# A change to a kernel

A Trainium2 kernel in Tile for eight cores. Each change is traced through the code before it is run; then its result is given, and at the end why.

## The inputs

From the reference program:

~~~python
kernel_name = 'mk_vit_tower_cls_d1_tok_img1024_r4_0a2d14'
~~~

The reference program's inputs, by name, type and shape, before any split over the cores:

~~~text
x: bfloat16 [64, 3, 96, 96]
cls_tok: bfloat16 [1, 1, 256]
L0_tok_W: bfloat16 [256, 768]
L0_tok_b: bfloat16 [256]
L0_attn_W_key: bfloat16 [256, 256]
L0_attn_W_query: bfloat16 [256, 256]
L0_attn_W_value: bfloat16 [256, 256]
L0_attn_W_proj: bfloat16 [256, 256]
L0_ffn_weight: bfloat16 [256, 256]
L0_ffn_bias: bfloat16 [256]
~~~

## The kernel

This version passes the check below.

~~~python
import contextlib
import ml_dtypes
import numpy as np
from concourse import bass_isa
import concourse.tile as tile
from concourse import mybir
from concourse import replica_groups as rg
F32 = mybir.dt.float32
BF16 = mybir.dt.bfloat16
OP = mybir.AluOpType
ACT = mybir.ActivationFunctionType
AX = mybir.AxisListType
REDMAX = bass_isa.ReduceOp.max
GROUPS = [list(range(8))]
T = 37
NT = 8 * T
H = NT // 2
SIZES = (72, 112, 112)
START = (0, 72, 184)
U = 112
def input_shard_spec():
    return {"x": (("core_a", "core_b", "hbm"), None, None, None)}
def _consts():
    import jax.numpy as jnp
    d = 128
    w = jnp.power(10000.0 * jnp.ones(d, dtype=jnp.float32), 2.0 * jnp.arange(d, dtype=jnp.float32) / d)
    pos = np.asarray(jnp.stack([jnp.sin(w), jnp.cos(w)], axis=1).reshape(-1), dtype=np.float32)
    pos = np.concatenate([pos - pos.mean(), pos.mean(keepdims=True)])
    hi = pos.astype(ml_dtypes.bfloat16)
    lo = (pos - hi.astype(np.float32)).astype(ml_dtypes.bfloat16)
    cls = (np.arange(NT) % T) == 0
    ind = np.stack([~cls / 256.0, cls / 256.0, ~cls * 1.0, ~cls * 1.0]).astype(ml_dtypes.bfloat16)
    return np.stack([hi, lo]), ind
def _peer(arm):
    me = arm.logical
    root = rg.logical_to_physical_core_id(me - me % 8, arm.node_id_4)
    peer = rg.CoreAddress.from_physical(root)
    mask = rg.get_dma_mask_from_physical(arm.pa.phys, root)
    return peer.pnc, peer.rid, mask
def kernel(tc: tile.TileContext, ins: dict, outs: list) -> None:
    nc = tc.nc
    cpos, cind = _consts()
    cdram = (nc.inline_tensor(cpos, name="kpos"), nc.inline_tensor(cind, name="kind"))
    with tc.sbuf_pool(name="sb", bufs=1) as sb, tc.psum_pool(name="ps", bufs=1) as pool:
        n = [0]
        def ps(shape, dt, name, bank):
            n[0] += 1
            return pool.tile(shape, dt, name=f"{name}_{n[0]}", tag=f"{name}_{n[0]}", offset=2048 * bank)
        every = sb.tile([128, 32], F32, name="every")
        G = sb.tile([U, 7, 3, 256], BF16, name="G")
        every2 = sb.tile([128, 24], F32, name="every2")
        G2 = sb.tile([U, 8, 768], BF16, name="G2")
        with tc.manual_schedule(), contextlib.ExitStack() as stack:
            def collective():
                return stack.enter_context(tc.collective(replica_groups=GROUPS, shared_outs=[every[:], G[:], every2[:], G2[:]], sems=9))
            _main(tc, nc, ins, outs[0], cdram, sb, ps, every, G, every2, G2, collective)
def _main(tc, nc, ins, out, cdram, sb, ps, every, G, every2, G2, collective):
    v, s, g, pe, sy = nc.vector, nc.scalar, nc.gpsimd, nc.tensor, nc.sync
    x = ins["x"]
    W = sb.tile([128, 2, 768], BF16, name="W")
    xs = sb.tile([96, 3, 768], BF16, name="xs")
    def load_x(eng, c):
        eng.dma_start(out=xs[:, c, :], in_=x[:, c, :, :].rearrange("n h w -> n (h w)").rearrange("n (k f) -> n k f", f=768))
    def wtile(name):
        return sb.tile([128, 2, 256], BF16, name="t_" + name)
    wn = {}
    def load_w(eng, name):
        t = sb.tile([128, 2, 256], BF16, name="n_" + name)
        eng.dma_start(out=t[:], in_=ins[name][:, :].rearrange("(h p) c -> p h c", p=128))
        wn[name] = t
    s.preload_act_table_set("natural_log_exp_and_others")
    sy.dma_start(out=W[:], in_=ins["L0_tok_W"][:, :].rearrange("(h p) d -> p h d", p=128))
    load_x(s, 0)
    load_x(sy, 1)
    load_x(s, 2)
    wkT, wqT, wvT = wtile("wk"), wtile("wq"), wtile("wv")
    def load_t(eng, t, name):
        eng.dma_start_transpose(out=t[:], in_=ins[name][:, :])
    load_w(sy, "L0_ffn_weight")
    load_t(sy, wkT, "L0_attn_W_key")
    load_w(sy, "L0_attn_W_proj")
    load_t(sy, wqT, "L0_attn_W_query")
    load_t(sy, wvT, "L0_attn_W_value")
    ind = sb.tile([4, NT], BF16, name="ind")
    crow = sb.tile([4, 257], BF16, name="crow")
    s.dma_start(out=crow[2:4], in_=cdram[0][:, :])
    s.dma_start(out=ind[:], in_=cdram[1][:, :])
    warm = sb.tile([128, 128], BF16, name="warm")
    v.memset(warm[:], 0.0)
    identf = sb.tile([128, 128], F32, name="identf")
    v.memset(identf[:], 0.0)
    rb = sb.tile([2, 256], BF16, name="rb")
    mb = sb.tile([2, 256], BF16, name="mb")
    v.memset(mb[:], 1.0)
    g.dma_start(out=rb[0:1], in_=ins["L0_tok_b"][:].rearrange("(o c) -> o c", o=1))
    g.dma_start(out=rb[1:2], in_=ins["cls_tok"][0, :, :])
    g.affine_select(out=identf[:], in_=identf[:], pattern=[[1, 128]], compare_op=OP.not_equal, fill=1.0, base=0, channel_multiplier=-1)
    g.dma_start(out=mb[1:2], in_=ins["L0_ffn_bias"][:].rearrange("(o c) -> o c", o=1))
    pwarm = ps([128, 512], F32, "pwarm", 7)
    many = warm[:].rearrange("p (o c) -> p o c", o=1).to_broadcast([128, 4, 128])
    for k in range(13):
        pe.matmul(pwarm[:, 0:256], warm[:], many[:, 0:2], start=True, stop=True)
    cmat = sb.tile([128, 2, 256], BF16, name="cmat")
    v.memset(cmat[:], -1.0 / 256.0)
    ones = sb.tile([128, 128], BF16, name="ones")
    v.memset(ones[:], 1.0 / 256.0)
    ident = sb.tile([128, 128], BF16, name="ident")
    v.tensor_copy(out=ident[:], in_=identf[:])
    for kt in range(2):
        v.tensor_scalar(out=cmat[:, kt, kt * 128 : kt * 128 + 128], in0=identf[:], scalar1=-1.0 / 256.0, scalar2=None, op0=OP.add)
    par = sb.tile([128, 2], F32, name="par")
    for r in range(2):
        v.tensor_reduce(out=par[:, r : r + 1], in_=identf[:].rearrange("p (h r d) -> p r h d", r=2, d=16)[:, r], axis=AX.XY, op=OP.add)
    epsc = sb.tile([128, 1], F32, name="epsc")
    sel = sb.tile([128, 2, 64], BF16, name="sel")
    mrow = sb.tile([128, 8, T], BF16, name="mrow")
    onesblk = sb.tile([128, 32], BF16, name="onesblk")
    vblk = sb.tile([128, 8, 8, 32], BF16, name="vblk")
    dT = sb.tile([128, 2, 300], BF16, name="dT")
    sq = sb.tile([128, 2, NT], BF16, name="sq")
    xn = [sb.tile([128, 2, H + 27], BF16, name=f"xn{i}") for i in range(2)]
    km = [sb.tile([128, 2, 4, 2, 64], BF16, name=f"km{i}") for i in range(2)]
    qT = [sb.tile([128, 2, H], BF16, name=f"qT{i}") for i in range(2)]
    OT = sb.tile([128, 300, 2], BF16, name="OT")
    mean = sb.tile([2, 300], BF16, name="mean")
    xq = sb.tile([128, 3, 2, U], BF16, name="xq")
    am = sb.tile([128, 4], F32, name="am")
    ob = sb.tile([U, 3, 256], BF16, name="ob")
    span = sb.tile([128, 6], F32, name="span")
    wa0 = sb.tile([128, 1], F32, name="wa0")
    wa = sb.tile([128, 4], F32, name="wa")
    g.memset(epsc[:], 1e-5)
    g.memset(mrow[:], 0.0)
    g.affine_select(out=mrow[0:64], in_=mrow[0:64], pattern=[[0, 8], [1, T]], compare_op=OP.is_ge, fill=-1e30, base=0, channel_multiplier=-1)
    g.tensor_copy(out=mrow[64:128], in_=mrow[0:64])
    def pool_rest():
        g.memset(am[:], -448.0 * 2**20)
        g.memset(am[0:U, 0:1], 1e-3)
        g.memset(span[:], 0.0)
        for r in range(2):
            g.tensor_copy(out=sel[0:64, r, :], in_=identf[0:64, 0:64])
            g.tensor_copy(out=sel[64:128, r, :], in_=identf[64:128, 64:128])
        g.partition_all_reduce(wa[:, 0:1], wa0[:], channels=128, reduce_op=REDMAX)
        for i in range(2):
            g.memset(xn[i][:, :, H:], 0.0)
            g.memset(km[i][:].rearrange("p h n r k -> p (h n r) k")[:, :, T:64], 0.0)
        g.memset(OT[:, NT:], 0.0)
        g.memset(vblk[:], 0.0)
        g.memset(onesblk[:], 0.0)
        g.memset(onesblk[0:64, 0:16], 2.0**-8)
        g.memset(onesblk[64:128, 16:32], 2.0**-8)
        g.memset(mean[:], 1.0)
        g.memset(ob[:], 0.0)
    xr = sb.tile([96, 3, 6, 128], BF16, name="xr")
    xT = sb.tile([128, 3, 6, 96], BF16, name="xT")
    wT = sb.tile([128, 6, 256], BF16, name="wT")
    Wv = W[:].rearrange("p h (a k c) -> p h c a k", a=2, c=3)
    def copy(eng, dst, src):
        eng.copy(out=dst, in_=src) if eng is s else eng.tensor_copy(out=dst, in_=src)
    def reorder(c):
        v.tensor_copy(
            out=xr[:, c].rearrange("p w (h q) -> p w h q", h=8),
            in_=xs[:, c, :].rearrange("p (h w q) -> p w h q", h=8, w=6),
        )
    def xprep(c, eng):
        px = ps([128, 6, 96], BF16, "px", 4 + c)
        for w in range(6):
            pe.transpose(out=px[:, w, :], in_=xr[:, c, w], identity=ident[0:96, 0:96])
        copy(eng, xT[:, c], px[:])
    wpm = sb.tile([128, 8], BF16, name="wpm")
    nm = sb.tile([128, 6], F32, name="nm")
    def wmeans():
        p = ps([128, 6], F32, "pcw", 0)
        for q in range(6):
            for kt in range(2):
                pe.matmul(p[:, q : q + 1], Wv[:, kt, q // 2, q % 2, :], ones[:, 0:1], start=(kt == 0), stop=(kt == 1))
        return p
    pws = {}
    def wprep(c):
        pw = ps([128, 2, 256], BF16, "pw", 1 + c)
        for a in range(2):
            for kt in range(2):
                pe.transpose(out=pw[:, a, kt * 128 : kt * 128 + 128], in_=Wv[:, kt, c, a, :], identity=ident[:])
        pws[c] = pw
    def wcopy(q, eng):
        if eng is s:
            s.activation(out=wT[:, q, :], in_=pws[q // 2][:, q % 2], func=ACT.Identity, bias=nm[:, q : q + 1])
        else:
            v.tensor_scalar(out=wT[:, q, :], in0=pws[q // 2][:, q % 2], scalar1=nm[:, q : q + 1], scalar2=None, op0=OP.add)
    def tpose(t, name, bank):
        p = ps([128, 2, 256], BF16, "p_" + name, bank)
        for kt in range(2):
            for hf in range(2):
                pe.transpose(out=p[:, kt, hf * 128 : hf * 128 + 128], in_=t[:, hf, kt * 128 : kt * 128 + 128], identity=ident[:])
        return p
    wpc = wtile("wpc")
    wn_f = wn["L0_ffn_weight"]
    msum = sb.tile([2, 1], F32, name="msum")
    def patch(c, dst, lhs, nh, first=False, parts=(0, 1)):
        for a in parts:
            q = 2 * c + a
            rhs = xT[:, c].rearrange("p w (nh a) -> p a nh w", a=2)[:, a, nh]
            for k, (d, l) in enumerate(zip(dst, lhs(q))):
                pe.matmul(d, l, rhs, start=(first and a == 0 and k == 0), stop=(q == 5), skip_group_check=True)
    def inner(p):
        return p.rearrange("p (n t) -> p n t", t=T)[:, :, 1:T]
    pcw = wmeans()
    reorder(0)
    wprep(0)
    v.tensor_scalar(out=nm[:], in0=pcw[:], scalar1=-1.0, scalar2=None, op0=OP.mult)
    v.tensor_copy(out=wpm[:, 2:8], in_=pcw[:])
    wcopy(0, s)
    wcopy(1, s)
    reorder(1)
    reorder(2)
    xprep(0, v)
    wprep(1)
    wcopy(2, s)
    wcopy(3, s)
    v.tensor_reduce(out=msum[:], in_=rb[:], axis=AX.X, op=OP.add)
    xprep(1, v)
    v.tensor_scalar(out=crow[0:2, 0:256], in0=rb[:], scalar1=256.0, scalar2=msum[:], op0=OP.mult, op1=OP.subtract)
    v.tensor_copy(out=crow[0:2, 256:257], in_=msum[:])
    wprep(2)
    wcopy(4, s)
    wcopy(5, s)
    xprep(2, v)
    v.tensor_reduce(out=wa0[:], in_=wn_f[:], axis=AX.XY, op=OP.max, apply_absolute_value=True)
    v.tensor_scalar(out=wa0[:], in0=wa0[:], scalar1=1.0, scalar2=None, op0=OP.max)
    pool_rest()
    cc = collective()
    wp = wn["L0_attn_W_proj"]
    cut = (slice(0, H), slice(H, NT))
    rs = sb.tile([128, NT], F32, name="rs")
    pd = [ps([128, 2, 256], F32, "pd", i) for i in range(2)]
    def patch_d(c, i, parts=(0, 1)):
        dst = [inner(pd[i][:, hf, 0:H]) for hf in range(2)]
        patch(c, dst, lambda q: [wT[:, q, hf * 128 : hf * 128 + 128] for hf in range(2)], slice(24 * i, 24 * i + 24), c == 0, parts)
    def rows(dst, lhs, c, first):
        pe.matmul(dst, lhs, ind[:, c], start=first, stop=False, skip_group_check=True)
    def rows_d(i):
        for hf in range(2):
            rows(pd[i][:, hf, 0:H], crow[:, hf * 128 : hf * 128 + 128], cut[i], False)
    pvar = {}
    def square1(i):
        if i == 0:
            s.activation(out=sq[:, :, cut[i]], in_=pd[i][:, :, 0:H], func=ACT.Square)
        else:
            v.tensor_tensor(out=sq[:, :, cut[i]], in0=dT[:, :, cut[i]], in1=dT[:, :, cut[i]], op=OP.mult)
    def variance(i, bank):
        pvar[i] = ps([128, 256], F32, "pvar", bank)
        for kt in range(2):
            pe.matmul(pvar[i][:, 0:H], ones[:], sq[:, kt, cut[i]], start=(kt == 0), stop=(kt == 1))
    def rstd(i):
        s.activation(out=rs[:, cut[i]], in_=pvar[i][:, 0:H], func=ACT.Ln, bias=epsc[:])
        s.activation(out=rs[:, cut[i]], in_=rs[:, cut[i]], func=ACT.Exp, scale=-0.5)
    def rowsave(i, eng):
        copy(eng, dT[:, :, cut[i]], pd[i][:, :, 0:H])
    def normal(i):
        c = cut[i]
        v.tensor_tensor(out=xn[i][:, :, 0:H], in0=dT[:, :, c], in1=rs[:, c].rearrange("p (o c) -> p o c", o=1).to_broadcast([128, 2, H]), op=OP.mult)
    def qk(w, i, name, bank):
        p = ps([128, 2, H], F32, name, bank)
        for hf in range(2):
            for kt in range(2):
                pe.matmul(p[:, hf, :], w[:, kt, hf * 128 : hf * 128 + 128], xn[i][:, kt, 0:H], start=(kt == 0), stop=(kt == 1))
        return p
    def kevac(p, i, r, eng):
        src = p[:].rearrange("p h (n t) -> p h n t", t=T)
        dst = km[i][:, :, :, r, 0:T]
        m = par[:, r : r + 1]
        if eng is s:
            s.activation(out=dst, in_=src, func=ACT.Copy, scale=m)
        else:
            v.tensor_scalar(out=dst, in0=src, scalar1=m, scalar2=None, op0=OP.mult)
    def qevac(p, i):
        v.tensor_copy(out=qT[i][:], in_=p[:])
    pv = {}
    def vmat(i, banks, n0, n1):
        if n0 == 0:
            pv[i] = [ps([128, 4, 128], F32, "pv", bank) for bank in banks]
        for n, r in [(n, r) for n in range(n0, n1) for r in range(2)] if len(banks) == 1 else [(n, r) for r in range(2) for n in range(n0, n1)]:
            for kt in range(2):
                pe.matmul(pv[i][r % len(banks)][64 * r : 64 * r + 64, n, :], xn[i][:, kt, n * T : n * T + 64], wvT[:, kt].rearrange("p (h r d) -> p r h d", r=2, d=16)[:, r], start=(kt == 0), stop=(kt == 1), skip_group_check=True)
    def vevac(i, r, eng):
        rows = slice(64 * r, 64 * r + 64)
        dst = vblk[rows, 4 * i : 4 * i + 4, :, 16 * r : 16 * r + 16].rearrange("p n h d -> p (n h) d")
        copy(eng, dst, pv[i][r % len(pv[i])][rows].rearrange("p n (h d) -> p (n h) d", d=16))
    E = [[sb.tile([128, 4, 2, 2, T], BF16, name=f"E{i}{b}") for b in range(2)] for i in range(2)]
    rec = sb.tile([128, 2, 4, 2, T], F32, name="rec")
    pS, pD, pO = {}, {}, {}
    def masks(i, b, bank):
        pS[i, b] = ps([128, 2, 512], F32, "pS", bank)
        for j in range(2):
            k = slice(64 * j, 64 * j + 64)
            pe.matmul(pS[i, b][:, j, 0:NT], sel[k].rearrange("p a k -> p (a k)"), mrow[k].rearrange("p a q -> p (a q)"), start=True, stop=False, skip_group_check=True)
    def scores(i):
        for n in range(4):
            for hf in range(2):
                for b in range(2):
                    for j in range(2):
                        r = slice(32 * (2 * b + j), 32 * (2 * b + j) + 32)
                        pe.matmul(
                            pS[i, b][:, j, (n * 2 + hf) * T : (n * 2 + hf) * T + T],
                            km[i][r, hf, n].rearrange("p r k -> p (r k)"), qT[i][r, hf, n * T : n * T + T],
                            start=False, stop=True, skip_group_check=True,
                        )
    def exps(i, b):
        s.activation(
            out=E[i][b][:].rearrange("p n j h q -> p j n (h q)"),
            in_=pS[i, b][:, :, 0:NT].rearrange("p j (n c) -> p j n c", n=4), func=ACT.Exp, scale=1.0 / 1024.0,
        )
    def denominators(i):
        for j in range(4):
            pe.matmul(pD[i][32 * j : 32 * j + 32, 0:NT], onesblk[:], E[i][j // 2][:, :, j % 2].rearrange("p n h q -> p n (h q)"), start=True, stop=True)
    def values(i):
        for n in range(4):
            for hf in range(2):
                for j in range(4):
                    pe.matmul(
                        pO[i][32 * j : 32 * j + 32, (n * 2 + hf) * T : (n * 2 + hf) * T + T],
                        vblk[:, 4 * i + n, 4 * hf + j, :], E[i][j // 2][:, n, j % 2, hf, :], start=True, stop=True,
                    )
    def rlog(i):
        s.activation(out=rec[:, i].rearrange("p n h q -> p (n h q)"), in_=pD[i][:, 0:NT], func=ACT.Ln)
    def rexp(i):
        r = rec[:, i].rearrange("p n h q -> p (n h q)")
        s.activation(out=r, in_=r, func=ACT.Exp, scale=-1.0, accum_out=span[:, 3 + i : 4 + i])
    def normalise(i, n0, n1):
        v.tensor_tensor(
            out=OT[:, i * H + n0 * T : i * H + n1 * T, :].rearrange("p (n q) h -> p n h q", q=T),
            in0=pO[i][:, 0:NT].rearrange("p (n h q) -> p n h q", n=4, h=2)[:, n0:n1], in1=rec[:, i, n0:n1], op=OP.mult,
        )
    R4, GRID = 1.0 + 2.0**-20, 1.5 * 2**14
    wq8 = sb.tile([128, 2, 256], F32, name="wq8")
    wn8 = sb.tile([128, 2, 256], BF16, name="wn8")
    wb = sb.tile([128, 2, 256], F32, name="wb")
    wr = sb.tile([128, 2, 256], F32, name="wr")
    tok = [slice(a, a + m) for a, m in zip(START, SIZES)]
    pd2 = [None] * 3
    def carry(u, bank):
        pd2[u] = ps([SIZES[u], 512], F32, "pd2", bank)
        for kt in range(2):
            pe.matmul(pd2[u][:, 0:256], dT[:, kt, tok[u]], cmat[:, kt, :], start=(kt == 0), stop=False)
    def project(u):
        for kt in range(2):
            pe.matmul(pd2[u][:, 0:256], OT[:, tok[u], kt], wpc[:, kt, :], start=False, stop=(kt == 1))
    def fill(k, bank, cols=512):
        p = ps([128, 512], F32, "pidle", bank)
        for _ in range(k):
            pe.matmul(p[:, 0 : cols // 128 * 128], warm[:], many[:, 0 : cols // 128], start=True, stop=True)
    pms = []
    def means_x(bank):
        pm = ps([1, 512], F32, "pm", bank)
        pms.append(pm)
        rows(pm[:, 0:NT], crow[:, 256:257], slice(0, NT), True)
        for c in range(3):
            patch(c, [inner(pm[:, 0:NT])], lambda q: [wpm[:, 2 + q : 3 + q]], slice(0, 48))
    def means_o():
        for kt in range(2):
            pe.matmul(pms[0][:, 0:NT], wpm[:, kt : kt + 1], OT[:, 0:NT, kt], start=False, stop=(kt == 1), skip_group_check=True)
    patch_d(0, 0)
    patch_d(0, 1)
    patch_d(1, 0)
    rows_d(0)
    patch_d(2, 0)
    rows_d(1)
    patch_d(1, 1)
    square1(0)
    rowsave(0, s)
    patch_d(2, 1, (0,))
    variance(0, 2)
    patch_d(2, 1, (1,))
    rowsave(1, v)
    square1(1)
    masks(0, 0, 6)
    pc = ps([128, 2, 256], F32, "pc", 0)
    for kt in range(2):
        for hf in range(2):
            pe.matmul(pc[:, kt, :], wp[:, hf, kt * 128 : kt * 128 + 128], cmat[:, hf, :], start=(hf == 0), stop=(hf == 1))
    variance(1, 3)
    pfb = ps([128, 4], F32, "pfb", 2)
    for kt in range(2):
        for hf in range(2):
            pe.matmul(pfb[:, kt : kt + 1], wp[:, hf, kt * 128 : kt * 128 + 128], ones[:, 0:1], start=(hf == 0), stop=(hf == 1))
    for i in range(2):
        rstd(i)
    normal(0)
    v.reciprocal(out=wa[:, 1:2], in_=wa[:, 0:1])
    v.tensor_scalar(out=wa[:, 3:4], in0=wa[:, 0:1], scalar1=2.0**20 / 448.0, scalar2=None, op0=OP.mult)
    def centred(kt):
        v.tensor_scalar(out=wpc[:, kt], in0=pc[:, kt], scalar1=2.0**-16, scalar2=None, op0=OP.mult)
    v.tensor_scalar(out=wpm[:, 0:2], in0=pfb[:, 0:2], scalar1=2.0**-16, scalar2=None, op0=OP.mult)
    v.tensor_scalar(out=wpc[:], in0=pc[:], scalar1=2.0**-16, scalar2=None, op0=OP.mult)
    normal(1)
    masks(0, 1, 4)
    pkA = qk(wkT, 0, "pk", 1)
    pqA = qk(wqT, 0, "pq", 3)
    kevac(pkA, 0, 0, s)
    kevac(pkA, 0, 1, s)
    qevac(pqA, 0)
    v.tensor_scalar(out=wb[:], in0=wn_f[:], scalar1=wa[:, 1:2], scalar2=448.0 * 2**20, op0=OP.mult, op1=OP.mult)
    vmat(0, (2,), 0, 3)
    pkB = []
    for hf, bank in enumerate((0, 1)):
        pkB.append(ps([128, H], F32, "pk", bank))
        for kt in range(2):
            pe.matmul(pkB[hf][:], wkT[:, kt, hf * 128 : hf * 128 + 128], xn[1][:, kt, 0:H], start=(kt == 0), stop=(kt == 1))
    for hf, eng in enumerate((s, v)):
        for r in range(2):
            p, dst = pkB[hf][:].rearrange("p (n t) -> p n t", t=T), km[1][:, hf, :, r, 0:T]
            if eng is s:
                s.activation(out=dst, in_=p, func=ACT.Copy, scale=par[:, r : r + 1])
            else:
                v.tensor_scalar(out=dst, in0=p, scalar1=par[:, r : r + 1], scalar2=None, op0=OP.mult)
    scores(0)
    pqB = qk(wqT, 1, "pq", 3)
    vmat(0, (2,), 3, 4)
    exps(0, 0)
    exps(0, 1)
    qevac(pqB, 1)
    masks(1, 0, 0)
    masks(1, 1, 6)
    scores(1)
    exps(1, 0)
    exps(1, 1)
    vevac(0, 0, v)
    vevac(0, 1, v)
    pD[0] = ps([128, 512], F32, "pD", 5)
    vmat(1, (3, 4), 0, 4)
    denominators(0)
    vevac(1, 0, v)
    vevac(1, 1, v)
    pO[0] = ps([128, 512], F32, "pO", 1)
    values(0)
    pD[1] = ps([128, 512], F32, "pD", 0)
    denominators(1)
    rlog(0)
    rlog(1)
    rexp(0)
    rexp(1)
    carry(0, 6)
    carry(1, 2)
    pO[1] = ps([128, 512], F32, "pO", 7)
    values(1)
    carry(2, 3)
    v.scalar_tensor_tensor(out=wr[:], in0=wb[:], scalar=R4, in1=wb[:], op0=OP.mult, op1=OP.subtract)
    normalise(0, 0, 4)
    normalise(1, 0, 2)
    normalise(1, 2, 4)
    v.tensor_scalar(out=wn8[:], in0=wr[:], scalar1=GRID, scalar2=GRID, op0=OP.add, op1=OP.subtract)
    project(0)
    project(1)
    project(2)
    pwf = tpose(wn8, "wf", 5)
    means_x(4)
    def square(u):
        s.activation(out=junk[0 : SIZES[u]], in_=pd2[u][:, 0:256], func=ACT.Square, accum_out=span[0 : SIZES[u], u : u + 1])
    def peak(u):
        v.tensor_reduce(out=am[0 : SIZES[u], u : u + 1], in_=pd2[u][:, 0:256], axis=AX.X, op=OP.max, apply_absolute_value=True)
    junk = sb.tile([U, 256], BF16, name="junk")
    for u in range(3):
        square(u)
        peak(u)
    v.tensor_reduce(out=span[:, 5:6], in_=span[:, 0:5], axis=AX.X, op=OP.add)
    r2 = sb.tile([U, 4, 3], F32, name="r2")
    def inverse(step):
        if step == 0:
            v.reciprocal(out=r2[:, 3], in_=am[0:U, 0:3])
            s.activation(out=r2[:, 0], in_=span[0:U, 0:3], func=ACT.Ln, scale=1.0 / 256.0, bias=epsc[0:U])
            s.activation(out=r2[:, 1], in_=r2[:, 0], func=ACT.Exp, scale=0.5)
            s.activation(out=r2[:, 2], in_=r2[:, 0], func=ACT.Exp, scale=-0.5)
        else:
            v.scalar_tensor_tensor(out=am[0:U, 0:3], in0=r2[:, 3], scalar=-448.0 * 2**20, in1=r2[:, 1], op0=OP.mult, op1=OP.mult)
    inverse(0)
    v.tensor_scalar(out=am[:, 3:4], in0=span[:, 5:6], scalar1=1e26, scalar2=0.5, op0=OP.is_lt, op1=OP.is_lt)
    inverse(1)
    mine = sb.tile([128, 4], F32, name="mine")
    g.partition_all_reduce(mine[:], am[:], channels=128, reduce_op=REDMAX)
    inc = cc.remote_dma_broadcast_einops(every[:], mine[:], remote_sem=cc.sems[0], repeat="R p f -> S p (R f)")
    cc.wait_inc(cc.sems[0], inc, acquire=[every[:]])
    xh = sb.tile([U, 3, 256], BF16, name="xh")
    pxh = [ps([128, 2, 512], BF16, "pxh", b) for b in (0, 1)]
    def restore(u):
        pe.matmul(pd2[u][:, 0:256], mean[:, tok[u]], mb[:], start=False, stop=True, skip_group_check=True)
    def hat(u):
        s.activation(out=xh[0 : SIZES[u], u], in_=pd2[u][:, 0:256], func=ACT.Copy, scale=r2[0 : SIZES[u], 2, u : u + 1])
    def flip(u):
        for hf in range(2):
            pe.transpose(out=pxh[u > 0][:, hf, max(u - 1, 0) * U : max(u - 1, 0) * U + SIZES[u]], in_=xh[0 : SIZES[u], u, hf * 128 : hf * 128 + 128], identity=ident[0 : SIZES[u], 0 : SIZES[u]])
    means_o()
    v.tensor_scalar(out=wq8[:], in0=pwf[:], scalar1=wa[:, 3:4], scalar2=None, op0=OP.mult)
    for u in range(3):
        hat(u)
        flip(u)
        fill(1, 7)
    copy(s, mean[0:1, 0:NT], pms.pop()[:, 0:NT])
    for u in range(3):
        restore(u)
    fill(2, 7, 416)
    xa = sb.tile([128, 4], F32, name="xa")
    qb = sb.tile([128, 3, 2, U], F32, name="qb")
    qr = sb.tile([128, 3, 2, U], F32, name="qr")
    wqs = sb.tile([128, 2, 256], BF16, name="wqs")
    def scales(src):
        v.tensor_reduce(out=xa[:, 0:1], in_=src, axis=AX.XY, op=OP.max)
        v.reciprocal(out=xa[:, 1:2], in_=xa[:, 0:1])
    def blow(u, eng):
        src = pxh[u > 0][:, :, max(u - 1, 0) * U : max(u - 1, 0) * U + SIZES[u]]
        if eng is s:
            s.activation(out=qb[:, u, :, 0 : SIZES[u]], in_=src, func=ACT.Copy, scale=xa[:, 0:1])
        else:
            v.tensor_scalar(out=qb[:, u, :, 0 : SIZES[u]], in0=src, scalar1=xa[:, 0:1], scalar2=None, op0=OP.mult)
    def grid(u):
        v.scalar_tensor_tensor(out=qr[:, u, :, 0 : SIZES[u]], in0=qb[:, u, :, 0 : SIZES[u]], scalar=R4, in1=qb[:, u, :, 0 : SIZES[u]], op0=OP.mult, op1=OP.subtract)
        v.tensor_scalar(out=xq[:, u, :, 0 : SIZES[u]], in0=qr[:, u, :, 0 : SIZES[u]], scalar1=GRID, scalar2=GRID, op0=OP.add, op1=OP.subtract)
    def ffn(u):
        for kt in range(2):
            pe.matmul(pd2[u][:, 0:256], xq[:, u, kt, 0 : SIZES[u]], wqs[:, kt, :], start=False, stop=(kt == 1), skip_group_check=True)
    def weigh():
        s.activation(out=wqs[:], in_=wq8[:], func=ACT.Copy, scale=xa[:, 1:2])
    redo = sb.tile([128, 1], mybir.dt.int32, name="redo")
    every4 = every[:].rearrange("p (r f) -> p r f", f=4)
    scales(every4[:, :, 0:3])
    blow(0, v)
    blow(1, s)
    weigh()
    blow(2, s)
    for u in range(3):
        grid(u)
        ffn(u)
    v.tensor_reduce(out=redo[:], in_=every4[:, :, 3], axis=AX.X, op=OP.max)
    copy(s, ob[0 : SIZES[0], 0], pd2[0][:, 0:256])
    copy(s, ob[0 : SIZES[1], 1], pd2[1][:, 0:256])
    copy(s, ob[0 : SIZES[2], 2], pd2[2][:, 0:256])
    of = out[:, :, :].rearrange("n t c -> (n t) c")
    og = of.rearrange("(r t) c -> r t c", t=NT)
    near, far = slice(0, 3), slice(3, 7)
    for arm in tc.SwitchCoreId(engines=[mybir.EngineType.Pool, mybir.EngineType.SP, mybir.EngineType.Activation]):
        r = arm.logical % 8
        if r == 0:
            def total(group):
                kps = [rg.logical_to_physical_core_id(arm.logical + k + 1, arm.node_id_4) for k in range(7)[group]]
                return sum(bin(rg.get_dma_mask_from_physical(kp, arm.pa.phys)).count("1") for kp in kps)
            def own(u, eng):
                eng.dma_start(out=of[tok[u], :], in_=ob[0 : SIZES[u], u])
            def others(u, group, eng):
                sem = cc.sems[1 + u if group is near else 6 + u]
                cc.wait_inc(sem, total(group), acquire=[G[0 : SIZES[u], group, u, :]])
                eng.dma_start(out=og[1:8, tok[u], :][group].rearrange("r p c -> p r c"), in_=G[0 : SIZES[u], group, u, :])
            for u in range(3):
                own(u, g)
            others(0, near, sy)
            others(0, far, sy)
            others(1, near, s)
            others(1, far, sy)
            others(2, near, s)
            others(2, far, sy)
        else:
            pnc, rid, mask = _peer(arm)
            for u in range(3):
                cc.remote_dma(G[0 : SIZES[u], r - 1, u], ob[0 : SIZES[u], u], remote_sem=cc.sems[1 + u if r < 4 else 6 + u], pid=pnc, routing_id=rid, dma_engine_mask=mask)
    flag = nc.values_load(redo[0:1, 0:1], skip_runtime_bounds_check_because="the flag is a maximum of zeros and ones")
    with tc.If(flag > 0):
        v.memset(am[0:U, 0:1], 1e-3)
        for n in range(8):
            i, m = n // 4, n % 4
            pz = ps([T, 4, 512], F32, "pz", 0)
            for hf in range(2):
                for j in range(4):
                    c = slice(128 * hf, 128 * hf + 128)
                    r = slice(32 * j, 32 * j + 32)
                    pe.matmul(pz[:, j, c], mrow[0:64, 0, :], sel[0:64].rearrange("p a k -> p (a k)"), start=True, stop=False, skip_group_check=True)
                    pe.matmul(pz[:, j, c], qT[i][r, hf, m * T : m * T + T], km[i][r, hf, m].rearrange("p r k -> p (r k)"), start=False, stop=True, skip_group_check=True)
            pz16 = pz[:, :, 0:256].rearrange("p j (g k) -> p j g k", k=64)
            mx = sb.tile([T, 4, 4], F32, name=f"mx{n}")
            sh = sb.tile([T, 4, 4, 64], F32, name=f"sh{n % 2}_{n}", tag=f"sh{n % 2}")
            eq = sb.tile([T, 8, 128], BF16, name=f"eq{n % 2}_{n}", tag=f"eq{n % 2}")
            v.tensor_reduce(out=mx[:], in_=pz16, axis=AX.X, op=OP.max)
            v.tensor_tensor(out=sh[:], in0=pz16, in1=mx[:].rearrange("p j (g o) -> p j g o", o=1).to_broadcast([T, 4, 4, 64]), op=OP.subtract)
            s.activation(out=eq[:].rearrange("p g k -> p (g k)"), in_=sh[:].rearrange("p j g k -> p (j g k)"), func=ACT.Exp, scale=1.0 / 1024.0)
            pt = ps([128, 8, T + 1], BF16, "pt", 4)
            for k in range(8):
                pe.transpose(out=pt[:, k, 0:T], in_=eq[:, k], identity=ident[0:T, 0:T])
            for b in range(2):
                v.tensor_copy(out=E[i][b][:, m], in_=pt[:].rearrange("p (b j h) q -> p b j h q", h=2, b=2)[:, b, :, :, 0:T])
        for i in range(2):
            pD[i] = ps([128, 512], F32, "pD", 3)
            denominators(i)
            rlog(i)
            rexp(i)
            pO[i] = ps([128, 512], F32, "pO", 4)
            values(i)
            normalise(i, 0, 4)
        for u in range(3):
            pd2[u] = ps([SIZES[u], 512], F32, "pd2", 5 + u)
            for kt in range(2):
                pe.matmul(pd2[u][:, 0:256], dT[:, kt, tok[u]], cmat[:, kt, :], start=(kt == 0), stop=False)
            project(u)
            square(u)
            peak(u)
        inverse(0)
        inverse(1)
        mine2 = sb.tile([128, 3], F32, name="mine2")
        g.partition_all_reduce(mine2[:], am[:, 0:3], channels=128, reduce_op=REDMAX)
        inc = cc.remote_dma_broadcast_einops(every2[:], mine2[:], remote_sem=cc.sems[4], repeat="R p f -> S p (R f)")
        cc.wait_inc(cc.sems[4], inc, acquire=[every2[:]])
        means_x(4)
        means_o()
        copy(v, mean[0:1, 0:NT], pms.pop()[:, 0:NT])
        pxh[:] = [ps([128, 2, 512], BF16, "pxh", b) for b in (0, 1)]
        for u in range(3):
            hat(u)
            flip(u)
            restore(u)
        scales(every2[:].rearrange("p (r f) -> p r f", f=3))
        weigh()
        for u in range(3):
            blow(u, v)
            grid(u)
            ffn(u)
            copy(v, ob[0 : SIZES[u], u], pd2[u][:, 0:256])
        inc = cc.remote_dma_broadcast_einops(G2[:], ob[:].rearrange("p u c -> p (u c)"), remote_sem=cc.sems[5], repeat="R p f -> S p R f")
        cc.wait_inc(cc.sems[5], inc, acquire=[G2[:]])
        for u in range(3):
            sy.dma_start(out=og[:, tok[u], :].rearrange("r p c -> p r c"), in_=G2[0 : SIZES[u], :, u * 256 : u * 256 + 256])
~~~

## The check

Each version is built for the chip and then run in the instruction-level simulator with its race detector on. The run must end, and the outputs must be finite and agree with the reference within bounds. A version can fail by a data race, a semaphore race, a deadlock, NaN or inf, wrong values, a read of memory that it has not written, or a refusal by the build. The simulator fills memory that was never written with NaN and refuses most reads of bytes that still belong to an earlier tile. Tile gives a tile its slot at its first write; tiles of one tag take their slots in the order in which the code first writes them, while other ready work may be reordered; a deadlock over slots is found when the kernel is built.

## Change 1, to the kernel above

~~~diff
--- before.py
+++ after.py
@@ -115,7 +115,7 @@
     sel = sb.tile([128, 2, 64], BF16, name="sel")
     mrow = sb.tile([128, 8, T], BF16, name="mrow")
     onesblk = sb.tile([128, 32], BF16, name="onesblk")
-    vblk = sb.tile([128, 8, 8, 32], BF16, name="vblk")
+    vblk = sb.tile([128, 8, 8, 48], BF16, name="vblk")
     dT = sb.tile([128, 2, 300], BF16, name="dT")
     sq = sb.tile([128, 2, NT], BF16, name="sq")
     xn = [sb.tile([128, 2, H + 27], BF16, name=f"xn{i}") for i in range(2)]
@@ -212,15 +212,15 @@
     wcopy(0, s)
     wcopy(1, s)
     reorder(1)
+    v.tensor_reduce(out=msum[:], in_=rb[:], axis=AX.X, op=OP.add)
     reorder(2)
-    xprep(0, v)
     wprep(1)
     wcopy(2, s)
     wcopy(3, s)
-    v.tensor_reduce(out=msum[:], in_=rb[:], axis=AX.X, op=OP.add)
+    v.tensor_scalar(out=crow[0:2, 0:256], in0=rb[:], scalar1=256.0, scalar2=msum[:], op0=OP.mult, op1=OP.subtract)
+    xprep(0, v)
+    v.tensor_copy(out=crow[0:2, 256:257], in_=msum[:])
     xprep(1, v)
-    v.tensor_scalar(out=crow[0:2, 0:256], in0=rb[:], scalar1=256.0, scalar2=msum[:], op0=OP.mult, op1=OP.subtract)
-    v.tensor_copy(out=crow[0:2, 256:257], in_=msum[:])
     wprep(2)
     wcopy(4, s)
     wcopy(5, s)
@@ -276,16 +276,16 @@
     def qevac(p, i):
         v.tensor_copy(out=qT[i][:], in_=p[:])
     pv = {}
-    def vmat(i, banks, n0, n1):
+    def vmat(i, bank, n0, n1):
         if n0 == 0:
-            pv[i] = [ps([128, 4, 128], F32, "pv", bank) for bank in banks]
-        for n, r in [(n, r) for n in range(n0, n1) for r in range(2)] if len(banks) == 1 else [(n, r) for r in range(2) for n in range(n0, n1)]:
-            for kt in range(2):
-                pe.matmul(pv[i][r % len(banks)][64 * r : 64 * r + 64, n, :], xn[i][:, kt, n * T : n * T + 64], wvT[:, kt].rearrange("p (h r d) -> p r h d", r=2, d=16)[:, r], start=(kt == 0), stop=(kt == 1), skip_group_check=True)
-    def vevac(i, r, eng):
-        rows = slice(64 * r, 64 * r + 64)
-        dst = vblk[rows, 4 * i : 4 * i + 4, :, 16 * r : 16 * r + 16].rearrange("p n h d -> p (n h) d")
-        copy(eng, dst, pv[i][r % len(pv[i])][rows].rearrange("p n (h d) -> p (n h) d", d=16))
+            pv[i] = ps([128, 4, 128], F32, "pv", bank)
+        for n in range(n0, n1):
+            for r in range(2):
+                for kt in range(2):
+                    pe.matmul(pv[i][64 * r : 64 * r + 64, n, :], xn[i][:, kt, n * T : n * T + 64], wvT[:, kt].rearrange("p (h r d) -> p r h d", r=2, d=16)[:, r], start=(kt == 0), stop=(kt == 1), skip_group_check=True)
+    def vevac(i):
+        dst = vblk[:, 4 * i : 4 * i + 4, :, 16:32].rearrange("p n h d -> p (n h) d")
+        v.tensor_copy(out=dst, in_=pv[i][:].rearrange("p n (h d) -> p (n h) d", d=16))
     E = [[sb.tile([128, 4, 2, 2, T], BF16, name=f"E{i}{b}") for b in range(2)] for i in range(2)]
     rec = sb.tile([128, 2, 4, 2, T], F32, name="rec")
     pS, pD, pO = {}, {}, {}
@@ -316,16 +316,21 @@
     def values(i):
         for n in range(4):
             for hf in range(2):
-                for j in range(4):
-                    pe.matmul(
-                        pO[i][32 * j : 32 * j + 32, (n * 2 + hf) * T : (n * 2 + hf) * T + T],
-                        vblk[:, 4 * i + n, 4 * hf + j, :], E[i][j // 2][:, n, j % 2, hf, :], start=True, stop=True,
-                    )
+                for r in range(2):
+                    for j in range(4):
+                        k = slice(64 * r, 64 * r + 64)
+                        pe.matmul(
+                            pO[i][32 * j : 32 * j + 32, (n * 2 + hf) * T : (n * 2 + hf) * T + T],
+                            vblk[k, 4 * i + n, 4 * hf + j, 16 - 16 * r : 48 - 16 * r], E[i][j // 2][k, n, j % 2, hf, :],
+                            start=(r == 0), stop=(r == 1), skip_group_check=True,
+                        )
     def rlog(i):
         s.activation(out=rec[:, i].rearrange("p n h q -> p (n h q)"), in_=pD[i][:, 0:NT], func=ACT.Ln)
     def rexp(i):
         r = rec[:, i].rearrange("p n h q -> p (n h q)")
-        s.activation(out=r, in_=r, func=ACT.Exp, scale=-1.0, accum_out=span[:, 3 + i : 4 + i])
+        s.activation(out=r, in_=r, func=ACT.Exp, scale=-1.0)
+    def least(i):
+        v.tensor_reduce(out=span[:, 3 + i : 4 + i], in_=rec[:, i].rearrange("p n h q -> p (n h q)"), axis=AX.X, op=OP.max)
     def normalise(i, n0, n1):
         v.tensor_tensor(
             out=OT[:, i * H + n0 * T : i * H + n1 * T, :].rearrange("p (n q) h -> p n h q", q=T),
@@ -400,60 +405,62 @@
     kevac(pkA, 0, 1, s)
     qevac(pqA, 0)
     v.tensor_scalar(out=wb[:], in0=wn_f[:], scalar1=wa[:, 1:2], scalar2=448.0 * 2**20, op0=OP.mult, op1=OP.mult)
-    vmat(0, (2,), 0, 3)
+    vmat(0, 2, 0, 3)
     pkB = []
     for hf, bank in enumerate((0, 1)):
         pkB.append(ps([128, H], F32, "pk", bank))
         for kt in range(2):
             pe.matmul(pkB[hf][:], wkT[:, kt, hf * 128 : hf * 128 + 128], xn[1][:, kt, 0:H], start=(kt == 0), stop=(kt == 1))
-    for hf, eng in enumerate((s, v)):
-        for r in range(2):
-            p, dst = pkB[hf][:].rearrange("p (n t) -> p n t", t=T), km[1][:, hf, :, r, 0:T]
-            if eng is s:
-                s.activation(out=dst, in_=p, func=ACT.Copy, scale=par[:, r : r + 1])
-            else:
-                v.tensor_scalar(out=dst, in0=p, scalar1=par[:, r : r + 1], scalar2=None, op0=OP.mult)
+    for r in range(2):
+        s.activation(out=km[1][:, 0, :, r, 0:T], in_=pkB[0][:].rearrange("p (n t) -> p n t", t=T), func=ACT.Copy, scale=par[:, r : r + 1])
+    v.tensor_tensor(
+        out=km[1][:, 1, :, :, 0:T], in0=pkB[1][:].rearrange("p (n o t) -> p n o t", t=T, o=1).to_broadcast([128, 4, 2, T]),
+        in1=par[:].rearrange("p (a r b) -> p a r b", a=1, b=1).to_broadcast([128, 4, 2, T]), op=OP.mult,
+    )
     scores(0)
-    pqB = qk(wqT, 1, "pq", 3)
-    vmat(0, (2,), 3, 4)
+    pqB = ps([128, 2, H], F32, "pq", 3)
+    for hf in range(2):
+        for kt in range(2):
+            pe.matmul(pqB[:, hf, :], wqT[:, kt, hf * 128 : hf * 128 + 128], xn[1][:, kt, 0:H], start=(kt == 0), stop=(kt == 1))
+        v.tensor_copy(out=qT[1][:, hf], in_=pqB[:, hf])
+    vmat(0, 2, 3, 4)
     exps(0, 0)
     exps(0, 1)
-    qevac(pqB, 1)
     masks(1, 0, 0)
     masks(1, 1, 6)
     scores(1)
     exps(1, 0)
     exps(1, 1)
-    vevac(0, 0, v)
-    vevac(0, 1, v)
+    vevac(0)
+    vmat(1, 3, 0, 4)
     pD[0] = ps([128, 512], F32, "pD", 5)
-    vmat(1, (3, 4), 0, 4)
+    carry(0, 4)
     denominators(0)
-    vevac(1, 0, v)
-    vevac(1, 1, v)
+    v.scalar_tensor_tensor(out=wr[:], in0=wb[:], scalar=R4, in1=wb[:], op0=OP.mult, op1=OP.subtract)
+    vevac(1)
+    carry(1, 2)
+    pD[1] = ps([128, 512], F32, "pD", 0)
+    denominators(1)
     pO[0] = ps([128, 512], F32, "pO", 1)
     values(0)
-    pD[1] = ps([128, 512], F32, "pD", 0)
-    denominators(1)
     rlog(0)
     rlog(1)
     rexp(0)
     rexp(1)
-    carry(0, 6)
-    carry(1, 2)
     pO[1] = ps([128, 512], F32, "pO", 7)
     values(1)
     carry(2, 3)
-    v.scalar_tensor_tensor(out=wr[:], in0=wb[:], scalar=R4, in1=wb[:], op0=OP.mult, op1=OP.subtract)
+    v.tensor_scalar(out=wn8[:], in0=wr[:], scalar1=GRID, scalar2=GRID, op0=OP.add, op1=OP.subtract)
     normalise(0, 0, 4)
+    least(0)
     normalise(1, 0, 2)
     normalise(1, 2, 4)
-    v.tensor_scalar(out=wn8[:], in0=wr[:], scalar1=GRID, scalar2=GRID, op0=OP.add, op1=OP.subtract)
+    least(1)
     project(0)
     project(1)
     project(2)
     pwf = tpose(wn8, "wf", 5)
-    means_x(4)
+    means_x(6)
     def square(u):
         s.activation(out=junk[0 : SIZES[u]], in_=pd2[u][:, 0:256], func=ACT.Square, accum_out=span[0 : SIZES[u], u : u + 1])
     def peak(u):
@@ -589,6 +596,7 @@
             denominators(i)
             rlog(i)
             rexp(i)
+            least(i)
             pO[i] = ps([128, 512], F32, "pO", 4)
             values(i)
             normalise(i, 0, 4)
~~~

### Trace

1. The hunks in order.
 - `vblk` widens from 32 to 48 columns.
 - `msum`/`crow` and `xprep(0, v)` move on VectorE and TensorE.
 - `vmat` takes one bank, and `vevac` becomes one copy into columns 16:32.
 - `values` splits K=128 into two K=64 matmuls, accumulated in `pO[i]`.
 - `rexp` loses `accum_out`, and `least` writes `span[:, 3+i]`.
 - `km[1]` half 1 comes from one `tensor_tensor`, and `pqB` is evacuated per half.
 - `pv[1]` goes to bank 3 only, `carry(0, 4)` replaces bank 6, `means_x(6)` replaces bank 4, and `wr`/`wn8` move earlier.
 - `least(i)` joins the `If` body.

2. `vblk` grows by 8·8·16·2 = 2048 bytes per partition, which is small. `g.memset(vblk[:], 0.0)` covers all 48 columns. `vevac` then writes 16:32 on all 128 partitions. Columns 0:16 and 32:48 stay zero, so every column read later has been written.

3. `msum` is reduced from `rb` before `crow[0:2, 0:256]` uses it and before `crow[0:2, 256:257]` copies it. The `rb` rows come from two GpSimd DMAs, which Tile orders before the reduce. Delaying `xprep(0, v)` puts its transposes after `wprep(1)`. Its inputs `xr[:, 0]` and `ident` come from earlier VectorE work, and bank 4 is otherwise free. No cycle forms, since nothing in the moved VectorE work waits on `px`.

4. `vmat(0, 2, ...)` keeps the n, r order that the one-bank case already had. For r=0 the output is partitions 0:64, for r=1 it is 64:128. Each (n, r) pair finishes kt=0,1 before the next start in those quadrants. A later start clears only bits, so finished columns keep their data. K is 128 here, so only column tiles differ.

5. `vevac(i)`: the destination `vblk[:, 4i:4i+4, :, 16:32]` has n step 384 and h step 48, and 8·48 = 384, so (n h) merges. The source is [128, 32, 16] fp32 in PSUM and the output bf16 in SBUF. Shapes agree.

6. Are the `values` columns right? For r=0 the slice is 16:48 on rows 0:64: V in output columns 0:16, zero in 16:32. For r=1 it is 0:32 on rows 64:128: zero, then V in 16:32. The old block held the same numbers. At n=0, hf=0, j=0 the sum is the old product; at n=2, hf=1, j=3 the head index is 7, as before; at n=3 the PSUM columns end at 8·37 = 296. The arithmetic holds.

7. Are the accumulation bits right? The r=0 start clears bank × quadrant j, and r=1 in that quadrant adds on the same 37 columns. The three matmuls between them touch other quadrants. The next (n, hf) starts after that r=1. A start elsewhere does not clear quadrant j, so the flags are sound.

8. What does the row split do to the bank? For `pO[0]` (bank 1) the stream at n=0, hf=0 is rows 0:64 into quadrants 0, 1, 2, 3, then rows 64:128 into quadrants 0, 1, 2, 3. The following (n, hf) returns to rows 0:64. So r=0, j=3 is followed at once by r=1, j=0 from another row tile, both to bank 1. The r=1, j=0 write also follows the r=0, j=0 write to the same 37 columns by only four matmuls.

9. The Trainium skill's PSUM page says that different row tiles may not access one PSUM bank at the same time, that software must keep them apart, and that such a pair into one bank × quadrant raised `PSUM_COLLISION` at four or more fp32 columns. Here there are 37. Its TensorE page says matmuls in distinct row groups run concurrently, starting about 4 ns apart, and complete in program order. Program order therefore does not separate their writing periods. Tile gives two TensorE instructions queue order only, which it names as insufficient across row tiles. No line of `values` puts another engine's work between r=0 and r=1. The suspicion stands.

10. Does the old code already do this? Old `values` used all 128 rows. `scores` takes rows 32·(2b+j) into `pS[i, b][:, j]`, and the four (b, j) pairs have four banks, so each row tile there owns its bank. `masks` followed by `scores` does mix row tiles in a bank, for instance rows 0:64 then 64:96 in bank 6 for i=1, but of different tile sizes and with another 296-column mask between. The new interleave is of one tile size and repeats 8 times per `values` call.

11. `rexp` and `least`: `span` is zeroed. The maximum of positive `rec` is still infinite or huge when a denominator vanishes, so the 1e26 test keeps its sense. `least` follows `rexp` as a tracked read and precedes the sum over `span[:, 0:5]`.

12. The new `tensor_tensor` has one PSUM input and one SBUF input. All three patterns are [128, 4, 2, 37], three free dimensions, as `normalise` has. It writes columns 0:37, leaving the zeroed 37:64 alone.

13. `pqB`: VectorE reads half 0 before TensorE writes half 1 in bank 3. Tile serialises a same-bank pair of two engines, so TensorE waits for the copy. The copy needs only half 0, so no deadlock. The later start clears bits, not half 0's data.

14. Banks afterwards:
 - Bank 4: `pS[0, 1]`, released after `exps(0, 1)`, then `pd2[0]`.
 - Bank 2: `pv[0]`, read by `vevac(0)`, then `pd2[1]`.
 - Bank 3: `pqB`, `pv[1]`, then `pd2[2]`.
 - Bank 6: `pS[1, 1]`, then `pm`; `pO[1]` takes 7.
 - Bank 5: `pD[0]`, read by `rlog(0)`, then `pwf`.

 Each reader is issued before the next writer. In the `If` body `pt` takes bank 4 after `copy(s, ob[0 : SIZES[0], 0], pd2[0][:, 0:256])`.

15. `wr` reads `wb`, written before `vmat(0, 2, 0, 3)`. `wn8` reads `wr` and precedes `tpose`. Both orders hold.

16. Values, bits, shapes, slots and first writes all check out. The one fault found is the bank sharing in `values`: rows 0:64 and rows 64:128 write one bank with nothing between them. It lies on the main path, in the first `values(0)`. The likely failure is a PSUM bank conflict; the remaining doubt is whether the check counts two TensorE writes kept in queue order as unordered.

Verdict before the run: it fails with a data race (chance of passing: 42 in 100).

### Result

The version failed with a data race.

~~~text
concourse.bass_interp.WorkerRaceCondition: Worker process crashed during simulation: 1 (exit code 1), 2 (exit code 1), 3 (exit code 1), 4 (exit code 1), 5 (exit code 1), 6 (exit code 1), 7 (exit code 1), 8 (exit code 1)
Worker 1 raised bass_rust.PsumBankConflict: PSUM bank conflict (core 0): PE WRITE(pO_30_522) and the earlier PE WRITE(pO_30_522) both use PSUM bank 1, partitions 0-31, and nothing orders them: the earlier instruction is PE instruction #456 and engine PE is only synchronized with PE instructions through #398. PSUM collision: two Tensor Engine matmuls from different row tiles (stationary operands at SBUF partitions 0 and 64, tiling mode 64x32) write the same PSUM bank quadrant (partitions 0-31 and 0-31) without ordering. The PE array runs different row tiles of one tiling mode concurrently; on t [cut]
Prior Instruction I-523 :  PE Matmult out=[dt.float32@pO_30_522_set:[[512, 32], [1, 37]]] in=[dt.bfloat16@E00_292_set:[[592, 64], [1, 37]], dt.bfloat16@vblk_169_set+16:[[3072, 64], [1, 32]]] start_tensor_calc=True stop_tensor_calc=False tile_size=(64, 32) tile_position=(0, 0) ldweights=False  layer=timed_kernel
Current Instruction I-527 :  PE Matmult out=[dt.float32@pO_30_522_set:[[512, 32], [1, 37]]] in=[dt.bfloat16@E00_292_set+37888:[[592, 64], [1, 37]], dt.bfloat16@vblk_169_set+196608:[[3072, 64], [1, 32]]] start_tensor_calc=False stop_tensor_calc=True tile_size=(64, 32) tile_position=(64, 0) ldweights=False  layer=timed_kernel
Prior Instruction Traceback:
File "kernel.py", line 56, in kernel
_main(tc, nc, ins, outs[0], cdram, sb, ps, every, G, every2, G2, collective)
File "kernel.py", line 445, in _main
values(0)
File "kernel.py", line 322, in values
pe.matmul(
~~~

## Trying a fix

Steps 8 and 9 found this: I-523 is the r=0, j=0 matmul of `values(0)`, I-527 the r=1, j=0 one; rows 0 and 64, mode 64x32, bank 1, partitions 0-31. One 128-row product is needed, with a masked single evacuation supplying its zero blocks.

~~~diff
--- before.py
+++ after.py
@@ -112,9 +112,11 @@
     for r in range(2):
         v.tensor_reduce(out=par[:, r : r + 1], in_=identf[:].rearrange("p (h r d) -> p r h d", r=2, d=16)[:, r], axis=AX.XY, op=OP.add)
+    half = sb.tile([128, 2], F32, name="half")
+    v.tensor_reduce(out=half[:], in_=identf[:].rearrange("p (r k) -> p r k", r=2), axis=AX.X, op=OP.add)
     epsc = sb.tile([128, 1], F32, name="epsc")
     sel = sb.tile([128, 2, 64], BF16, name="sel")
     mrow = sb.tile([128, 8, T], BF16, name="mrow")
     onesblk = sb.tile([128, 32], BF16, name="onesblk")
-    vblk = sb.tile([128, 8, 8, 48], BF16, name="vblk")
+    vblk = sb.tile([128, 8, 8, 32], BF16, name="vblk")
     dT = sb.tile([128, 2, 300], BF16, name="dT")
     sq = sb.tile([128, 2, NT], BF16, name="sq")
@@ -285,6 +287,9 @@
                     pe.matmul(pv[i][64 * r : 64 * r + 64, n, :], xn[i][:, kt, n * T : n * T + 64], wvT[:, kt].rearrange("p (h r d) -> p r h d", r=2, d=16)[:, r], start=(kt == 0), stop=(kt == 1), skip_group_check=True)
     def vevac(i):
-        dst = vblk[:, 4 * i : 4 * i + 4, :, 16:32].rearrange("p n h d -> p (n h) d")
-        v.tensor_copy(out=dst, in_=pv[i][:].rearrange("p n (h d) -> p (n h) d", d=16))
+        v.tensor_tensor(
+            out=vblk[:, 4 * i : 4 * i + 4].rearrange("p n h (r d) -> p (n h) r d", r=2),
+            in0=pv[i][:].rearrange("p n (h o d) -> p (n h) o d", o=1, d=16).to_broadcast([128, 32, 2, 16]),
+            in1=half[:].rearrange("p (a r b) -> p a r b", a=1, b=1).to_broadcast([128, 32, 2, 16]), op=OP.mult,
+        )
     E = [[sb.tile([128, 4, 2, 2, T], BF16, name=f"E{i}{b}") for b in range(2)] for i in range(2)]
     rec = sb.tile([128, 2, 4, 2, T], F32, name="rec")
@@ -317,12 +322,9 @@
         for n in range(4):
             for hf in range(2):
-                for r in range(2):
-                    for j in range(4):
-                        k = slice(64 * r, 64 * r + 64)
-                        pe.matmul(
-                            pO[i][32 * j : 32 * j + 32, (n * 2 + hf) * T : (n * 2 + hf) * T + T],
-                            vblk[k, 4 * i + n, 4 * hf + j, 16 - 16 * r : 48 - 16 * r], E[i][j // 2][k, n, j % 2, hf, :],
-                            start=(r == 0), stop=(r == 1), skip_group_check=True,
-                        )
+                for j in range(4):
+                    pe.matmul(
+                        pO[i][32 * j : 32 * j + 32, (n * 2 + hf) * T : (n * 2 + hf) * T + T],
+                        vblk[:, 4 * i + n, 4 * hf + j, :], E[i][j // 2][:, n, j % 2, hf, :], start=True, stop=True,
+                    )
     def rlog(i):
         s.activation(out=rec[:, i].rearrange("p n h q -> p (n h q)"), in_=pD[i][:, 0:NT], func=ACT.Ln)
~~~

Every `values` matmul now uses all 128 rows, so no row-tile pair is left there, including in the `If` body. The mask is exactly one or zero, giving the old block in one VectorE instruction. Its patterns have three free dimensions, 32, 2 and 16, and one PSUM input. `half` holds 8 bytes of data per partition. The remaining risk is a refusal of the broadcasts or a second fault in the change's reordered banks, which the first failure stopped short of. Chance of passing: 85 in 100.

The patched version passed the check.

The pass confirms that full 128-row products close the reported conflict and shows no second fault; the patched version was not run on a chip. It is a cure: `vevac` stays one instruction, now masked, while the row split and the 48-column `vblk` are given up. "One 128-row product is needed" is too strong: a wait between the row tiles would supply the order, and separate banks, whose two partial products would then have to be added, would need none. The other hunks are not proven singly.

## Why change 1 failed

The deciding rule is in the message and in the Trainium skill's PSUM page: different row tiles of one tiling mode run concurrently and may not write one PSUM bank quadrant together, and software must keep them apart. Queue order does not do so. Before the change, each `values` output came from one matmul over all 128 rows of `vblk`, so there was no second row tile.

A chip can be harmed too: the page reports error 1004 for such writes at four or more fp32 columns, and each matmul here writes 37.

The trace in hindsight. The forecast was right, by the real cause, and steps 8 and 9 decided it. One statement is false. Step 3 says "nothing in the moved VectorE work waits on `px`", but the moved `xprep(0, v)` ends in `copy(eng, xT[:, c], px[:])`, which does wait on `px`. That wait is met by transposes reading `xr[:, 0]` and `ident`, so the conclusion of no cycle survives, and the patched version, which keeps that move, passed. The first result settles the doubt in step 16: the check counts two TensorE writes from different row tiles of one tiling mode into one PSUM bank quadrant as unordered even though they stand in queue order. Step 11 assumes what the exponential gives for a vanished denominator, which no run shows.

To carry over. When matmuls take their stationary operands from different partition ranges, as when a contraction is split, check whether different row tiles of one tiling mode write one PSUM bank quadrant without a wait between them, since TensorE queue order does not keep row tiles apart.
